# A change to a kernel

A Trainium2 kernel in raw Bass. Each change is traced through the code before it is run; then its result is given, and at the end why.

## The inputs

From the reference program:

~~~python
kernel_name = 'mk_decoder_preln_d1_seqx_r4_b651c7'
~~~

The reference program's inputs, by name, type and shape:

~~~text
x: float32 [8, 256, 256]
ctx_1024: float32 [8, 256, 256]
L0_attn_Wq: float32 [256, 256]
L0_attn_bq: float32 [256]
L0_attn_Wk: float32 [256, 256]
L0_attn_bk: float32 [256]
L0_attn_Wv: float32 [256, 256]
L0_attn_bv: float32 [256]
L0_attn_Wo: float32 [256, 256]
L0_attn_bo: float32 [256]
L0_xattn_wq_w: float32 [256, 256]
L0_xattn_wq_b: float32 [256]
L0_xattn_wk_w: float32 [256, 256]
L0_xattn_wk_b: float32 [256]
L0_xattn_wv_w: float32 [256, 256]
L0_xattn_wv_b: float32 [256]
L0_xattn_wc_w: float32 [256, 256]
L0_xattn_wc_b: float32 [256]
L0_ffn_Wr: float32 [256, 8]
L0_ffn_br: float32 [8]
L0_ffn_W1: float32 [8, 256, 1024]
L0_ffn_b1: float32 [8, 1024]
L0_ffn_W2: float32 [8, 1024, 256]
L0_ffn_b2: float32 [8, 256]
~~~

## The kernel

This version passes the check below. Parts that the changes do not touch are left out, as marked.

~~~python
from contextlib import ExitStack
import numpy as np
import concourse.bass as bass
from concourse import mybir
F32 = mybir.dt.float32
F16 = mybir.dt.float16
I32 = mybir.dt.int32
U32 = mybir.dt.uint32
ALU = mybir.AluOpType
ACT = mybir.ActivationFunctionType
AX = mybir.AxisListType
P = 128
BATCH, SEQ, D = 8, 256, 256
H, DH = 16, 16
KD = D // P
T = SEQ // P
NT = BATCH * T
# ... lines 18 to 20 left out
E, TOP, DFF = 8, 2, 1024
# ... lines 22 to 26 left out
ROWS = TOKENS + P
EPS = 1e-5
# ... lines 29 to 33 left out
U_SC = [u for u in range(4, S2_USES) if u not in U_RT]
U_WO, O_USES = 2, 3
# ... lines 36 to 46 left out
def routing_constants():
    e, p = np.arange(E), np.arange(P)[:, None]
    before = np.concatenate([e[None, :] < e[:, None], e[None, :] <= e[:, None]])
# ... lines 50 to 63 left out
def build(nc, x, ctxT, w_qkv, b_qkv, w_o, b_o, wx_q, wx_k, wx_v, wx_c, bx_q, bx_k, bx_v, bx_c,
          wr, br, w1, b1, w2, b2, cos, sin, cumsum_m, ident, rank_m, route_c, spare_x, spare_rows, rows, out):
    with ExitStack() as ctx:
        scope = ctx
        def sb(name, shape, dt=F32):
            return scope.enter_context(nc.sbuf_tensor(name, shape, dt))
        def sem(name):
            return ctx.enter_context(nc.semaphore(name))
        X = sb("X", [P, NT * D])
        wxq_sb = sb("wxq_sb", [P, KD, D])
        wxkv_sb = sb("wxkv_sb", [P, 2, KD, D])
        wxc_sb = sb("wxc_sb", [P, KD, D])
        bxq_sb = sb("bxq_sb", [P, KD])
        bxk_sb = sb("bxk_sb", [P, KD])
        bxv_sb = sb("bxv_sb", [P, KD])
        bxc_sb = sb("bxc_sb", [P, D])
        cum_sb = sb("cum_sb", [P, KD, D])
        wr_sb = sb("wr_sb", [P, KD, E])
        br_sb = sb("br_sb", [P, E])
        b1_sb = sb("b1_sb", [P, E * KF])
# ... lines 84 to 95 stand in the diff
        staged = [sb(f"staged{i}", [P, DFF]) for i in range(2)]
# ... lines 97 to 102 stand in the diff
        weights_in = [*staged, *(kv[:, c].rearrange("p k s -> p (k s)") for c in range(2))]
# ... lines 104 to 135 left out
        x3T = wxkv_sb[:, :, :, :].rearrange("p w k n -> p (w k n)").rearrange("p (k s) -> p k s", s=XC)
        cross = ctx.enter_context(ExitStack())
        scope = cross
        xn2 = sb("xn2", [P, TC, D])
        xT = sb("xT", [P, KD, XC])
        q_exp = sb("q_exp", [P, KD, XC])
        q_relu = sb("q_relu", [P, KD, XC])
        xn3 = sb("xn3", [P, TC, D])
        xs = sb("xs", [P, TC, 2 * D], F16)
        lg = sb("lg", [P, TC, E])
        best_v = sb("best_v", [P, TC, 8])
        best_e = sb("best_e", [P, TC, 8], U32)
# ... lines 148 to 205 left out
        s2_ps = [ctx.enter_context(nc.psum_tensor(f"s2_ps{i}", [P, 512], F32)) for i in range(2)]
# ... lines 207 to 226 left out
        ln_stats = sem("ln_stats")
        ln_mv = sem("ln_mv")
        var_ready = sem("var_ready")
        guess_ready = sem("guess_ready")
        newton_step = sem("newton_step")
        ln_rstd = sem("ln_rstd")
# ... lines 233 to 245 left out
        xb_ready = sem("xb_ready")
# ... lines 247 to 252 left out
        o_moved = sem("o_moved")
# ... lines 254 to 260 left out
        x_done = sem("x_done")
# ... lines 262 to 265 left out
        xc_normed = sem("xc_normed")
        x3_normed = sem("x3_normed")
        k_heads_ready = sem("k_heads_ready")
        ratio_ready = sem("ratio_ready")
        q_heads_ready = sem("q_heads_ready")
        mixed_ready = sem("mixed_ready")
        x3_high = sem("x3_high")
        x3_low = sem("x3_low")
        rows_stored = sem("rows_stored")
        x_stored = sem("x_stored")
        spare_stored = sem("spare_stored")
        best_found = sem("best_found")
        best_kept = sem("best_kept")
# ... lines 279 to 309 left out
        second_low_dve = sem("second_low_dve")
# ... lines 311 to 321 stand in the diff
            return n, bank, sum(u[3] == bank for u in X_ORDER[:n])
        def x_arrived(eng, what, c, part=0):
            n, bank, _ = x_use(what, c, part)
            eng.wait_ge(x_done, n + 1)
            return x_ps[bank], x_moved[bank]
# ... lines 327 to 340 stand in the diff
            return count if isinstance(count, int) else eng.to_reg(count)
        def seq_rows(b):
            return X[:, bass.ds(b % BATCH * (T * D), T * D)].rearrange("p (t d) -> p t d", t=T)
# ... lines 344 to 388 left out
        LN0, XN0 = BATCH + 1, T * (BATCH + 1)
        block = ctx.enter_context(nc.Block())
        @block.sync
        def _(sp):
# ... lines 393 to 431 left out
            def second_layer(u):
                place = second_place(u)
                if u >= len(weights_in):
                    second_split(sp, u - len(weights_in))
                elif place < KD:
                    sp.wait_ge(w_low, 2 * E - KD + place + 1)
                else:
                    for half in range(2):
                        n, _, _ = x_use("wc", place - KD, half)
# ... lines 441 to 456 stand in the diff
            second_layer(2)
            second_layer(4)
            second_layer(5)
            second_layer(3)
            store_x(1)
            store_rows(0)
            second_layer(6)
            store_x(2)
            sp.dma_start(route_sb[:, :], route_c).then_inc(route_loaded, 16)
            sp.dma_start(rank_sb[:, :], rank_m).then_inc(route_loaded, 16)
            second_layer(7)
            second_layer(8)
# ... lines 469 to 477 stand in the diff
                second_split(sp, u)
# ... lines 479 to 498 stand in the diff
                nc.gpsimd.tensor_tensor(newton[:, 0, c], guess[:, c], guess[:, c], ALU.mult).then_inc(newton_step, 1)
                pool.wait_ge(newton_step, 3 * n + 1)
                nc.gpsimd.tensor_tensor(newton[:, 1, c], newton[:, 0, c], var_eps[:, c], ALU.mult).then_inc(newton_step, 1)
                pool.wait_ge(half_set, 1)
# ... lines 503 to 509 stand in the diff
                if not isinstance(b, int) or b >= 2:
                    pool.wait_ge(pv_done, GROUPS * (b - 1) + 1)
                nc.gpsimd.tensor_tensor(v1[o][:, :, :, 0:DH], v_raw[:, :, :].rearrange("p t (h d) -> p t h d", d=DH),
                                        bqkv_sb[:, 2 * D:].rearrange("p (h d) -> p h d", d=DH).unsqueeze(1)
                                        .to_broadcast([P, T, H, DH]), ALU.add).then_inc(v_ready, 1)
            def low_parts(b, k):
# ... lines 516 to 518 left out
                dst = W1[:, bass.ds(b, 1), k, :, :]
                nc.gpsimd.tensor_tensor(dst[:, 0, 1, :], staged[k][:, :], dst[:, 0, 0, :],
                                        ALU.subtract).then_inc(w_low, 1)
            def add_output_bias(b):
                pool.wait_ge(wo_loaded, 32)
                pool.wait_ge(xn_ready, T * b + T)
                rows = seq_rows(b)
# ... lines 526 to 545 left out
            def shift(b, o, t):
                last_two = [s2_slot(b, U_SC[g]) for g in (PAIRS * t + PAIRS - 2, PAIRS * t + PAIRS - 1)]
                moved = [at(pool, n + 1) for _, n in last_two]
# ... lines 549 to 551 left out
                nc.gpsimd.tensor_scalar(q_stack[o][:, t, :, ROW_MAX], mx[:, t, :], -1.0, None,
                                        ALU.mult).then_inc(negm_ready, 1)
            def ratios(c):
                for m in range(KD):
                    pool.wait_ge(cum_moved, KD * c + m + 1)
# ... lines 557 to 573 stand in the diff
                nc.gpsimd.tensor_tensor(second_half(W2[:, :, :, 1, :], u), loaded_half(u), second_half(W2[:, :, :, 0, :], u),
                                        ALU.subtract).then_inc(w_low, 1)
# ... lines 576 to 582 stand in the diff
                    values(j + 1, 1 - o)
# ... lines 584 to 596 left out
                    low_parts(j + 2, 0)
# ... lines 598 to 604 stand in the diff
                    ratios(0)
# ... lines 606 to 612 left out
            def first_mixing(n):
# ... lines 614 to 620 left out
                if n == 3:
                    chunk_deviation(2, 2)
                    add_cross_bias(1)
# ... lines 624 to 635 stand in the diff
            pool.wait_ge(stacks_cleared, 3)
            nc.gpsimd.memset(k_stack[:, :, :, ROW_MAX:ROW_MAX + 1], 1.0).then_inc(consts_set, 1)
# ... lines 638 to 662 stand in the diff
            def gather(i, o, copies):
# ... lines 664 to 680 left out
            def add(i, o, copies):
                nc.gpsimd.tensor_copy(add_ids[o][:, :], block_rows[:, bass.ds(i, 1)]).then_inc(ids_copied, 1)
                copied, have, before = at(pool, copies + 1), at(pool, i + 1), at(pool, 16 * i)
# ... lines 684 to 703 left out
        def _(act):
# ... lines 705 to 720 left out
            def move_even_kT(b, o, r):
# ... lines 722 to 724 left out
                dst = kT[o][:, 8 * r:8 * r + 8, :].rearrange("p (a two) s -> p a two s", two=2)
                nc.scalar.copy(dst[0:64, :, 0, :], src[0:64]).then_inc(even_kT_moved, 1)
            def move_qmT(b, o, t):
                bank, _ = s2_slot(b, U_RT[t])
                act.wait_ge(s2_done, S2_USES * b + U_RT[t] + 1)
                src = s2_ps[bank][:, :].bitcast(F16).rearrange("p (a s) -> p a s", s=P)
# ... lines 731 to 744 left out
            def second_layer(u):
                place = second_place(u)
                high = second_half(W2[:, :, :, 0, :], u)
                act.wait_ge(w_loaded[place], 16 * second_loads(u))
                if u in DVE_HALVES:
                    nc.scalar.activation(high, loaded_half(u), ACT.Copy, scale=WSCALE).then_inc(w_high, 1)
                else:
                    nc.scalar.activation(loaded_half(u), loaded_half(u), ACT.Copy, scale=WSCALE).then_inc(w_scaled, 1)
                    act.wait_ge(w_scaled, 2 * E + pool_halves(u) + 1)
                    nc.scalar.copy(high, loaded_half(u)).then_inc(w_high, 1)
            def elu_parts(src, bias, exp, relu):
                nc.scalar.activation(exp, src, ACT.Exp, bias=bias)
                return nc.scalar.activation(relu, src, ACT.Relu, bias=bias)
            def key_parts(c):
                for m in range(KD):
# ... lines 760 to 762 left out
                    elu_parts(key_ps[c % 2][m], bxk_sb[:, m:m + 1], k_exp[c % 2][:, m, :], k_relu[c % 2][:, m, :]).then_inc(k_moved, 1)
            def move_xT(c):
                for k in range(KD):
# ... lines 766 to 794 stand in the diff
                        also(g + 1)
                also(0)
                if stages[0]:
# ... lines 798 to 810 stand in the diff
                    move_qmT(j + 1, 1 - o, 0)
# ... lines 812 to 841 left out
            def last_mixing(n):
# ... lines 843 to 853 left out
                if n == 10:
                    high_rows(0)
                    second_layer(2)
# ... lines 857 to 875 stand in the diff
            nc.scalar.activation(v_exp[:, :], v_gap[:, :], ACT.Exp).then_inc(gap_exp, 1)
            for u in range(10, 2 * E):
                second_layer(u)
# ... lines 879 to 896 left out
        def _(dve):
            def statistics(b):
                rows = seq_rows(b)
# ... lines 900 to 908 left out
            def normalise(b):
                rows = seq_rows(b)
# ... lines 911 to 938 left out
            def maxima(b, first, count):
                for g in range(first, first + count):
                    t, pair = divmod(g, PAIRS)
                    bank, _ = s2_slot(b, U_SC[g])
# ... lines 943 to 959 left out
            def residual(b):
                dve.wait_ge(wo_done, b + 1)
                dve.wait_ge(xb_ready, b + 1)
                rows = seq_rows(b)
                nc.vector.tensor_tensor(rows, o_ps[:, :].rearrange("p (t d) -> p t d", t=T), rows,
                                        ALU.add).then_inc(o_moved, 1)
            def second_low(u):
                dve.wait_ge(w_high, 2 * E + u + 1)
                nc.vector.scalar_tensor_tensor(second_half(W2[:, :, :, 1, :], u), loaded_half(u), WSCALE,
                                               second_half(W2[:, :, :, 0, :], u), ALU.mult,
                                               ALU.subtract).then_inc(second_low_dve, 1)
            def key_heads(c):
                for m in range(KD):
                    dve.wait_ge(k_moved, KD * c + m + 1)
                    nc.vector.scalar_tensor_tensor(k_exp[c % 2][:, m, :], k_exp[c % 2][:, m, :], 1.0, k_relu[c % 2][:, m, :],
                                                   ALU.min, ALU.add).then_inc(k_heads_ready, 1)
            def inverse_sums(c, m):
                dve.wait_ge(cum_done, KD * c + m + 1)
                nc.vector.reciprocal(kv[:, c, m, :], key_ps[c % 2][m]).then_inc(cum_moved, 1)
            def weighted_values(c):
                for m in range(KD):
                    dve.wait_ge(v_done, KD * c + m + 1)
                    dve.wait_ge(ratio_ready, KD * c + m + 1)
# ... lines 983 to 1039 stand in the diff
                        maxima(j + 1, first, count)
# ... lines 1041 to 1112 left out
            def first_mixing(n):
# ... lines 1114 to 1122 left out
                if n == 7:
                    chunk_statistics(2, 2)
                if n == 9:
                    normalise_chunk(2, 2)
# ... lines 1127 to 1132 stand in the diff
                    chunk_statistics(3, 0)
                    normalise_chunk(3, 0)
                if n == 6:
# ... lines 1136 to 1141 stand in the diff
                nc.vector.memset(heads[0:64, :, 1, :], 0.0).then_inc(keys_cleared, 1)
                nc.vector.memset(heads[64:128, :, 0, :], 0.0).then_inc(keys_cleared, 1)
            dve.sem_inc(o_moved, 1)
# ... lines 1145 to 1147 left out
            dve.wait_ge(wqkv_loaded, 64)
# ... lines 1149 to 1175 stand in the diff
            nc.vector.tensor_tensor(oh[:, :, :, :], top_e[:, :, :].unsqueeze(3).to_broadcast(by_choice),
                                    const("experts").unsqueeze(1).unsqueeze(1).to_broadcast(by_choice),
                                    ALU.is_equal).then_inc(routed, 1)
            dve.wait_ge(routed, 1)
            nc.vector.tensor_tensor(oh_any[:, 0:NT, :], oh[:, 0], oh[:, 1], ALU.add).then_inc(choices_ready, 1)
            dve.wait_ge(gap_exp, 1)
            nc.vector.tensor_scalar(v_sum[:, :], v_exp[:, :], 1.0, None, ALU.add).then_inc(routed, 1)
# ... lines 1183 to 1199 left out
            nc.vector.tensor_tensor(bounds_of[:, :, :], const("before").rearrange("p (w e) -> p w e", e=E),
                                    expert_blocks[:, :].unsqueeze(1).to_broadcast([P, 2 * E, E]), ALU.mult).then_inc(routed, 1)
# ... lines 1202 to 1219 left out
            nc.vector.scalar_tensor_tensor(pos[:, :], block_f[:, :], float(-P), place[:, :], ALU.mult, ALU.add).then_inc(routed, 1)
# ... lines 1221 to 1227 stand in the diff
                nc.vector.tensor_tensor(pos_oh[q], const("positions").unsqueeze(1).to_broadcast([P, 8, P]),
                                        pos[:, j].unsqueeze(2).to_broadcast([P, 8, P]), ALU.is_equal).then_inc(pos_ready, 1)
            dve.wait_ge(gates_split, 2)
            for w in range(2):
                nc.vector.tensor_tensor(table[:, :, 1 + w, :], table[:, :, 0, :],
                                        gate_parts[:, w, :].unsqueeze(2).to_broadcast(by_block), ALU.mult).then_inc(table_ready, 1)
            dve.wait_ge(table_ready, 2)
            for k in range(TOP):
                tiles = table[:, k * NT:(k + 1) * NT, 0, :]
                nc.vector.tensor_tensor(tiles, tiles, const("tokens").unsqueeze(2).to_broadcast([P, NT, NB]),
                                        ALU.mult).then_inc(table_ready, 1)
# ... lines 1239 to 1245 stand in the diff
            nc.vector.reduce_sum(owner[:, :], reached[:, :, :], AX.X).then_inc(routed, 1)
# ... lines 1247 to 1315 left out
        def _(pe):
# ... lines 1317 to 1371 left out
            def key_scores(b, o, g):
                quad, kt = divmod(g, T)
                if g == 0:
                    for u in U_RT:
                        s2_arrived(b, u)
                    pe.wait_ge(v_moved, KD * NC)
                if g >= 2:
                    pe.wait_ge(exp_done, GROUPS * b + g - 1)
                for n in range(4):
                    h = 4 * quad + n
                    last = nc.tensor.matmul(s_ps[g % 2][:, n, :], kT[o][:, h, kt * P:(kt + 1) * P],
                                            qmT[:, h // 2, :], start=True, stop=True)
                last.then_inc(scores_ready, 1)
# ... lines 1385 to 1406 left out
            def project_features(dst, m, w, rhs):
                for k in range(KD):
                    last = nc.tensor.matmul(dst, w[:, k, m * P:(m + 1) * P], rhs[:, k, :], start=(k == 0), stop=(k == KD - 1))
                return last
# ... lines 1411 to 1428 left out
            def x_bank(what, c, part=0):
                _, bank, before = x_use(what, c, part)
                if before > 0:
                    pe.wait_ge(x_moved[bank], before)
                elif bank == 0:
                    pe.wait_ge(s1_moved, S1_USES * BATCH)
                elif bank <= 2:
                    pe.wait_ge(s2_moved[bank - 1], S2_USES // 2 * BATCH)
                else:
# ... lines 1438 to 1470 stand in the diff
                s1, s2, s3 = stages
                def probabilities(g):
                    if s3:
                        weigh_values(j, o, g)
                        if g + 2 < GROUPS:
                            key_scores(j, o, g + 2)
                    also(g + 1)
                def s2_scores(first, count):
                    if s2:
                        row_scores(j + 1, 1 - o, first, count)
# ... lines 1481 to 1491 stand in the diff
                    project(j + 2, U_QK[0], 0, 0, 2 * D)
                probabilities(0)
# ... lines 1494 to 1509 left out
                probabilities(7)
                if s2:
# ... lines 1512 to 1520 stand in the diff
                    transpose_shifted(j + 1, 1 - o, 1)
                if s1:
# ... lines 1523 to 1562 left out
            def last_mixing(n):
# ... lines 1564 to 1566 left out
                if n in (2, 3):
                    project_mixture(0, n - 2)
                if n in (4, 5):
# ... lines 1570 to 1578 stand in the diff
            pe.wait_ge(consts_set, 3)
            iterations(pe, step, (first_keys, last_keys), (first_mixing, last_mixing))
            def transpose_both(what, c):
# ... lines 1582 to 1600 stand in the diff
            rank_flat = s2_ps[0][:, 0:(NT + 1) * E]
# ... lines 1602 to 1606 left out
            pe.wait_ge(table_ready, 2 + TOP)
# ... lines 1608 to 1638 left out
            def second_layer(i, o, e):
                w = W2[:, bass.ds(e, 1), :, :, :]
                if not isinstance(i, int) or i >= 2:
                    pe.wait_ge(y_ready, i - 1)
                for k in range(KF):
                    if k % (KF // 2) == 0:
                        pe.wait_ge(lo_split, 2 * i + k // (KF // 2) + 1)
                    for n, (wp, hp) in enumerate(PASSES):
                        last = nc.tensor.matmul(y_ps[o], (hid_hi, hid_lo)[hp][o][:, k, :], w[:, 0, k, wp, :],
                                                start=(k + n == 0), stop=(n == 2 and k == KF - 1))
                last.then_inc(second_done, 1)
# ... lines 1650 to 1672 left out
    halves = head_halves()
# ... lines 1674 to 1695 left out
    rows = nc.dram_tensor("rows", (ROWS, 2 * D), F16, kind="Internal").ap()
    out = nc.dram_tensor("out_0", (ROWS, D), F32, kind="ExternalOutput").ap()
    build(nc, rows=rows, out=out, **args)
    got = run_bass_kernel_spmd(nc, [arrays], core_ids=[0]).results[0]["out_0"]
    return got[:TOKENS].reshape(BATCH, SEQ, D)
~~~

## The check

Each version is built for the chip and then run in the instruction-level simulator with its race detector on. The run must end, and the outputs must be finite and agree with the reference within bounds. A version can fail by a data race, a semaphore race, a deadlock, NaN or inf, wrong values, a read of memory that it has not written, or a refusal by the build. The simulator fills memory that was never written with NaN and refuses most reads of bytes that still belong to an earlier tile. The race detector takes semaphore waits and drains, with what follows from them, as order. Queue order serves between TensorE's matmuls and transposes, except in the row-tile case below; on another engine it does not order a compute instruction's write after an earlier compute instruction's read, whatever the distance. It also counts as data races, when nothing orders them, two engines on one PSUM bank and 32-partition quadrant, reads included; two matmuls from different row tiles of one tiling mode into one bank and quadrant; and two Pool instructions in which different Q7 cores both read or both write the same 16 partitions, the cores being counted from each operand's start partition. A wait on an engine's compute instruction covers its earlier compute instructions. Most reads of SBUF or PSUM bytes last written under another tensor's name are refused, padding included.

## Change 1, to the kernel above

~~~diff
--- before.py
+++ after.py
@@ -84,12 +84,12 @@
         id_sb = sb("id_sb", [P, P])
         id16 = sb("id16", [P, P], F16)
         stats = sb("stats", [P, 4, 6])
-        mv = sb("mv", [P, 4, 2])
+        mv = sb("mv", [P, 2 * 4, 2])
         var_eps = sb("var_eps", [P, 4])
         minus_half = sb("minus_half", [P, 4])
         guess = sb("guess", [P, 4])
         newton = sb("newton", [P, 3, 4])
-        rstd = sb("rstd", [P, 4])
+        rstd = sb("rstd", [P, 2 * 4])
         top_v = sb("top_v", [P, TOP, NT])
         top_e = sb("top_e", [P, TOP, NT])
         W1 = sb("W1", [P, E, KD, 2, DFF], F16)
@@ -97,6 +97,8 @@
         XC = 4 * P
         NC = TOKENS // XC
         TC = XC // P
+        PIECES = [*((c * TC, TC) for c in range(NC - 1)), *((NT - n * T, T) for n in (2, 1))]
+        NP = len(PIECES)
         below = ctx.enter_context(ExitStack())
         scope = below
         kv = sb("kv", [P, NC, KD, XC])
@@ -311,11 +313,12 @@
         X_ORDER = [("xT", 0, 0, 0), ("xT", 0, 1, 0), ("q", 0, 0, 0), ("q", 0, 1, 0), ("xT", 1, 0, 0), ("xT", 1, 1, 0),
                    ("q", 1, 0, 0), ("q", 1, 1, 0),
                    ("xT", 2, 0, 1), ("xT", 2, 1, 2), ("wc", 0, 0, 0), ("wc", 0, 1, 1), ("q", 2, 0, 2), ("q", 2, 1, 0),
-                   ("wc", 1, 0, 1), ("wc", 1, 1, 2), ("x3T", 0, 0, 0), ("x3T", 0, 1, 1),
-                   ("logits", 0, 0, 2), ("wc", 2, 0, 5), ("wc", 2, 1, 6), ("xT", 3, 0, 3), ("xT", 3, 1, 4),
-                   ("q", 3, 0, 0), ("q", 3, 1, 1), ("x3T", 1, 0, 2), ("x3T", 1, 1, 5), ("logits", 1, 0, 6),
-                   ("wc", 3, 0, 3), ("wc", 3, 1, 4), ("x3T", 2, 0, 0), ("x3T", 2, 1, 1), ("logits", 2, 0, 2),
-                   ("x3T", 3, 0, 5), ("x3T", 3, 1, 6), ("logits", 3, 0, 3)]
+                   ("wc", 1, 0, 1), ("wc", 1, 1, 2), ("x3T", 0, 0, 0), ("x3T", 0, 1, 1), ("xT", 3, 0, 3), ("xT", 3, 1, 4),
+                   ("logits", 0, 0, 2), ("q", 3, 0, 0), ("q", 3, 1, 1), ("wc", 2, 0, 5), ("wc", 2, 1, 6),
+                   ("xT", 4, 0, 3), ("xT", 4, 1, 4), ("q", 4, 0, 2), ("q", 4, 1, 0), ("x3T", 1, 0, 1), ("x3T", 1, 1, 5),
+                   ("wc", 3, 0, 6), ("logits", 1, 0, 3), ("wc", 4, 0, 4), ("x3T", 2, 0, 2), ("x3T", 2, 1, 0),
+                   ("logits", 2, 0, 1), ("x3T", 3, 0, 5), ("x3T", 3, 1, 6), ("logits", 3, 0, 2),
+                   ("x3T", 4, 0, 3), ("x3T", 4, 1, 4), ("logits", 4, 0, 0)]
         def x_use(what, c, part=0):
             n = [u[:3] for u in X_ORDER].index((what, c, part))
             bank = X_ORDER[n][3]
@@ -327,14 +330,37 @@
         def x_left(eng, what, c, part=0):
             _, bank, before = x_use(what, c, part)
             eng.wait_ge(x_moved[bank], before + 1)
-        LN_ORDER = [(2, 0), (2, 1), (2, 2), (3, 0), (2, 3), (3, 1), (3, 2), (3, 3)]
+        LN_ORDER = [(2, 0), (2, 1), (2, 2), (2, 3), (3, 0), (3, 1), (2, 4), (3, 2), (3, 3), (3, 4)]
+        def ln_use(which, c):
+            n = LN_ORDER.index((which, c))
+            base, before = n % 2 * 4, sum(PIECES[p][1] for _, p in LN_ORDER[:n])
+            return n, before, slice(base, base + PIECES[c][1])
+        def tiles_to(c):
+            return sum(PIECES[c])
+        def beside(c):
+            n = PIECES[c][1]
+            return slice(n, 2 * n) if c == NP - 1 else slice(0, n)
+        def tokens_beside(c):
+            return slice(beside(c).start * P, beside(c).stop * P)
+        SHARERS = NP - 2
+        def mixing_rows(c):
+            return xn2[:, beside(c), :]
         def normalised(which, c):
-            return xn2 if which == 2 or c == NC - 2 else xn3
+            return mixing_rows(c) if which == 2 or c == NC - 2 else xn3[:, beside(c), :]
         def row_parts(c):
             return q_relu[:, :, :].rearrange("p k s -> p (k s)").bitcast(F16).rearrange(
-                "p (t d) -> p t d", t=TC) if c == NC - 2 else xs
+                "p (t d) -> p t d", t=TC) if c == NC - 2 else xs[:, beside(c), :]
         def chunk_rows(c):
-            return X[:, c * TC * D:(c + 1) * TC * D].rearrange("p (t d) -> p t d", d=D)
+            first, n = PIECES[c]
+            return X[:, first * D:(first + n) * D].rearrange("p (t d) -> p t d", d=D)
+        def dram_rows(array, c):
+            first, n = PIECES[c]
+            return array[first * P:(first + n) * P, :].rearrange("(t p) d -> p t d", p=P)
+        def mixture(c, m):
+            first, n = PIECES[c]
+            return kv[:, first // TC, m, first % TC * P:(first % TC + n) * P]
+        def halves(c):
+            return range(PIECES[c][1] // 2)
         def s2_slot(b, u):
             return u % 2, S2_USES // 2 * b + u // 2
         def at(eng, count):
@@ -441,16 +467,15 @@
                         sp.wait_ge(x_done, n + 1)
                 sp.dma_start(loaded_half(u), second_half(w2.rearrange("e (k p) n -> p e k n", p=P), u)).then_inc(w_loaded[place], 16)
             def store_x(c):
-                for half in range(2):
+                for half in halves(c):
                     x_left(sp, "wc", c, half)
-                sp.dma_start(out[c * XC:(c + 1) * XC, :].rearrange("(t p) d -> p t d", p=P), chunk_rows(c)).then_inc(x_stored, 16)
+                sp.dma_start(dram_rows(out, c), chunk_rows(c)).then_inc(x_stored, 16)
             def store_rows(c):
                 sp.wait_ge(x3_high, c + 1)
                 sp.wait_ge(x3_low, c + 1)
                 if c == NC - 2:
                     sp.wait_ge(rows_stored, 16 * c)
-                sp.dma_start(rows[c * XC:(c + 1) * XC, :].rearrange("(t p) d -> p t d", p=P),
-                             row_parts(c)[:, :, :]).then_inc(rows_stored, 16)
+                sp.dma_start(dram_rows(rows, c), row_parts(c)).then_inc(rows_stored, 16)
             second_layer(0)
             second_layer(1)
             store_x(0)
@@ -469,9 +494,11 @@
             store_rows(1)
             second_layer(9)
             store_x(3)
+            store_x(4)
             store_rows(2)
             second_layer(10)
             store_rows(3)
+            store_rows(4)
             for u in range(11, 2 * E):
                 second_layer(u)
             for u in range(2 * E - len(weights_in), 2 * E):
@@ -479,20 +506,20 @@
             sp.dma_start(b2_sb[:, :, :].rearrange("p e n -> p (e n)"),
                          b2.rearrange("e n -> (e n)").partition_broadcast(P)).then_inc(b2_loaded, 16)
             sp.wait_ge(spare_stored, 32)
-            sp.wait_ge(x_stored, 16 * NC)
-            sp.wait_ge(rows_stored, 16 * NC)
+            sp.wait_ge(x_stored, 16 * NP)
+            sp.wait_ge(rows_stored, 16 * NP)
             sp.wait_ge(added, 16 * NB)
         CROSS_LOADS, KEYS_LOADS = 7 * 16, 5 * 16
         @block.gpsimd
         def _(pool):
             nc.gpsimd.memset(minus_half[:, :], -0.5).then_inc(half_set, 1)
             pool.wait_ge(half_set, 1)
-            def inverse_deviation(n, tiles, stats_done):
-                c = slice(0, tiles)
+            def inverse_deviation(n, stats_done, of):
+                c = slice(0, of.stop - of.start)
                 stats_done, halved = at(pool, stats_done), at(pool, 3 * n + 2)
                 pool.wait_ge(half_set, 1)
                 pool.wait_ge(ln_mv, stats_done)
-                nc.gpsimd.tensor_scalar(var_eps[:, c], mv[:, c, 1], EPS, None, ALU.add).then_inc(var_ready, 1)
+                nc.gpsimd.tensor_scalar(var_eps[:, c], mv[:, of, 1], EPS, None, ALU.add).then_inc(var_ready, 1)
                 pool.wait_ge(var_ready, n + 1)
                 nc.gpsimd.tensor_tensor(guess[:, c], var_eps[:, c], minus_half[:, c], ALU.pow).then_inc(guess_ready, 1)
                 pool.wait_ge(guess_ready, n + 1)
@@ -503,7 +530,7 @@
                 pool.wait_ge(newton_step, halved)
                 nc.gpsimd.tensor_scalar(newton[:, 2, c], newton[:, 1, c], -0.5, 1.5, ALU.mult, ALU.add).then_inc(newton_step, 1)
                 pool.wait_ge(newton_step, 3 * n + 3)
-                nc.gpsimd.tensor_tensor(rstd[:, c], guess[:, c], newton[:, 2, c], ALU.mult).then_inc(ln_rstd, 1)
+                nc.gpsimd.tensor_tensor(rstd[:, of], guess[:, c], newton[:, 2, c], ALU.mult).then_inc(ln_rstd, 1)
             def values(b, o):
                 for u in U_V:
                     pool.wait_ge(s1_moved, S1_USES * b + u + 1)
@@ -557,17 +584,17 @@
                     nc.gpsimd.tensor_tensor(kv[:, c, m, :], k_exp[c % 2][:, m, :], kv[:, c, m, :],
                                             ALU.mult).then_inc(ratio_ready, 1)
             def chunk_deviation(which, c):
-                n = LN_ORDER.index((which, c))
-                inverse_deviation(LN0 + n, TC, XN0 + TC * (n + 1))
+                n, before, of = ln_use(which, c)
+                inverse_deviation(LN0 + n, XN0 + before + PIECES[c][1], of)
             def add_cross_bias(c):
                 pool.wait_ge(cross_loaded, CROSS_LOADS)
-                pool.wait_ge(xc_normed, TC * c + TC)
-                nc.gpsimd.tensor_tensor(chunk_rows(c), chunk_rows(c), bxc_sb[:, :].unsqueeze(1).to_broadcast([P, TC, D]),
+                pool.wait_ge(xc_normed, tiles_to(c))
+                nc.gpsimd.tensor_tensor(chunk_rows(c), chunk_rows(c), bxc_sb[:, :].unsqueeze(1).to_broadcast([P, PIECES[c][1], D]),
                                         ALU.add).then_inc(xc_ready, 1)
             def mix(c):
                 for m in range(KD):
                     pool.wait_ge(q_heads_ready, KD * c + m + 1)
-                    nc.gpsimd.tensor_tensor(kv[:, c, m, :], q_exp[:, m, :], kv[:, c, m, :],
+                    nc.gpsimd.tensor_tensor(mixture(c, m), q_exp[:, m, tokens_beside(c)], mixture(c, m),
                                             ALU.mult).then_inc(mixed_ready, 1)
             def second_low(u):
                 pool.wait_ge(w_high, 2 * E + u + 1)
@@ -576,7 +603,7 @@
             def low_rows(c):
                 pool.wait_ge(x3_high, c + 1)
                 rows_of = row_parts(c)
-                nc.gpsimd.tensor_tensor(rows_of[:, :, D:], normalised(3, c)[:, :, :], rows_of[:, :, 0:D], ALU.subtract).then_inc(x3_low, 1)
+                nc.gpsimd.tensor_tensor(rows_of[:, :, D:], normalised(3, c), rows_of[:, :, 0:D], ALU.subtract).then_inc(x3_low, 1)
             def step(j, o, stages, also):
                 also(0)
                 if stages[1]:
@@ -598,7 +625,7 @@
                 if stages[1]:
                     shift(j + 1, 1 - o, 1)
                 if stages[0]:
-                    inverse_deviation(j + 3, T, T * (j + 3) + T)
+                    inverse_deviation(j + 3, T * (j + 3) + T, slice(0, T))
                 also(3)
             def first_keys(n):
                 if n == 2:
@@ -624,12 +651,15 @@
             def last_mixing(n):
                 if n == 0:
                     mix(1)
+                    chunk_deviation(2, 3)
                 if n == 1:
                     add_cross_bias(2)
                     second_low(0)
                     chunk_deviation(3, 0)
                 if n == 2:
+                    add_cross_bias(3)
                     mix(2)
+                    chunk_deviation(3, 1)
                     second_low(2)
             for stack in (*q_stack, k_stack):
                 nc.gpsimd.memset(stack[:, :, :, ROW_MAX:ROW_MAX + DH], 0.0).then_inc(stacks_cleared, 1)
@@ -638,25 +668,27 @@
             for i in range(2):
                 nc.gpsimd.memset(v1[i][:, :, :, DH:], 1.0).then_inc(consts_set, 1)
             pool.wait_ge(consts_set, 3)
-            inverse_deviation(0, T, T)
+            inverse_deviation(0, T, slice(0, T))
             pool.wait_ge(wqkv_loaded, 64)
             iterations(pool, step, (first_keys, last_keys), (first_mixing, last_mixing))
-            chunk_deviation(2, 3)
             low_rows(0)
-            add_cross_bias(3)
-            chunk_deviation(3, 1)
+            chunk_deviation(2, 4)
             mix(3)
+            add_cross_bias(4)
+            low_rows(1)
+            mix(4)
             chunk_deviation(3, 2)
-            low_rows(1)
+            chunk_deviation(3, 3)
+            chunk_deviation(3, 4)
+            low_rows(2)
+            low_rows(3)
+            low_rows(4)
             second_low(4)
-            chunk_deviation(3, 3)
-            low_rows(2)
             second_low(6)
-            low_rows(3)
             for u in (*range(8, 12), 14, 15):
                 second_low(u)
-            pool.wait_ge(rows_stored, 16 * NC)
-            pool.wait_ge(x_stored, 16 * NC)
+            pool.wait_ge(rows_stored, 16 * NP)
+            pool.wait_ge(x_stored, 16 * NP)
             pool.wait_ge(spare_stored, 32)
             pool.wait_ge(experts_ready, 2)
             pool.wait_ge(ids_ready, 1)
@@ -766,29 +798,29 @@
                     src, moved = x_arrived(act, "xT", c, k)
                     if c == 0 and k == 0:
                         act.wait_ge(lo_ready, 3 * T * BATCH)
-                    nc.scalar.copy(xT[:, k, :], src).then_inc(moved, 1)
+                    nc.scalar.copy(xT[:, k, tokens_beside(c)], src[:, 0:PIECES[c][1] * P]).then_inc(moved, 1)
             def query_parts(c):
                 act.wait_ge(cross_loaded, CROSS_LOADS)
                 for m in range(KD):
                     src, moved = x_arrived(act, "q", c, m)
                     if c > 0:
                         act.wait_ge(mixed_ready, KD * c)
-                    elu_parts(src, bxq_sb[:, m:m + 1], q_exp[:, m, :], q_relu[:, m, :]).then_inc(moved, 1)
+                    elu_parts(src[:, 0:PIECES[c][1] * P], bxq_sb[:, m:m + 1], q_exp[:, m, tokens_beside(c)], q_relu[:, m, tokens_beside(c)]).then_inc(moved, 1)
             def move_x3T(c):
                 for k in range(KD):
                     src, moved = x_arrived(act, "x3T", c, k)
                     if c > 0 and k == 0:
                         x_arrived(act, "logits", c - 1)
-                    nc.scalar.copy(x3T[:, k, :], src).then_inc(moved, 1)
+                    nc.scalar.copy(x3T[:, k, tokens_beside(c)], src[:, 0:PIECES[c][1] * P]).then_inc(moved, 1)
             def high_rows(c):
-                act.wait_ge(x3_normed, TC * c + TC)
+                act.wait_ge(x3_normed, tiles_to(c))
                 if c == NC - 2:
-                    act.wait_ge(q_heads_ready, KD * NC)
+                    act.wait_ge(q_heads_ready, KD * NP)
                 elif c > 0:
                     act.wait_ge(rows_stored, 16 * min(c, NC - 2))
-                nc.scalar.copy(row_parts(c)[:, :, 0:D], normalised(3, c)[:, :, :]).then_inc(x3_high, 1)
+                nc.scalar.copy(row_parts(c)[:, :, 0:D], normalised(3, c)).then_inc(x3_high, 1)
             def step(j, o, stages, also):
-                def s3(*groups):
+                def probabilities(*groups):
                     for g in groups:
                         if stages[2]:
                             exponentials(j, g)
@@ -798,13 +830,13 @@
                     move_xnT(j + 2)
                 if stages[1]:
                     move_even_kT(j + 1, 1 - o, 1)
-                s3(0, 1)
+                probabilities(0, 1)
                 if stages[0]:
                     first_layer(j + 2, 0)
-                s3(2, 3, 4)
+                probabilities(2, 3, 4)
                 if stages[0]:
                     high_parts(j + 2, o, 0)
-                s3(5, 6, 7)
+                probabilities(5, 6, 7)
                 if stages[0]:
                     high_parts(j + 2, o, 1)
                 if stages[1]:
@@ -857,19 +889,23 @@
             act.wait_ge(consts_set, 3)
             iterations(act, step, (first_keys, last_keys), (first_mixing, last_mixing))
             act.wait_ge(o_moved, 1 + O_USES * BATCH)
+            move_xT(3)
+            query_parts(3)
+            move_xT(4)
             second_layer(3)
-            move_xT(3)
-            second_layer(4)
-            query_parts(3)
+            query_parts(4)
             move_x3T(1)
             high_rows(1)
-            second_layer(5)
+            second_layer(4)
             move_x3T(2)
             high_rows(2)
+            move_x3T(3)
+            high_rows(3)
+            second_layer(5)
+            move_x3T(4)
+            high_rows(4)
             second_layer(6)
             second_layer(7)
-            move_x3T(3)
-            high_rows(3)
             second_layer(8)
             second_layer(9)
             act.wait_ge(gap_ready, 1)
@@ -983,57 +1019,59 @@
                     nc.vector.scalar_tensor_tensor(kv[:, c, m, :], key_ps[c % 2][m], bxv_sb[:, m:m + 1], kv[:, c, m, :],
                                                    ALU.add, ALU.mult).then_inc(v_moved, 1)
             def chunk_statistics(which, c):
-                n = LN_ORDER.index((which, c))
+                _, before, of = ln_use(which, c)
                 if which == 3:
-                    for half in range(2):
+                    for half in halves(c):
                         x_left(dve, "wc", c, half)
-                for t in range(TC):
+                for t in range(PIECES[c][1]):
                     nc.vector.bn_stats(stats[:, t, :], chunk_rows(c)[:, t, :]).then_inc(ln_stats, 1)
-                for t in range(TC):
-                    dve.wait_ge(ln_stats, XN0 + TC * n + t + 1)
-                    nc.vector.bn_aggr(mv[:, t, :], stats[:, t, :]).then_inc(ln_mv, 1)
+                for t in range(PIECES[c][1]):
+                    dve.wait_ge(ln_stats, XN0 + before + t + 1)
+                    nc.vector.bn_aggr(mv[:, of.start + t, :], stats[:, t, :]).then_inc(ln_mv, 1)
             def normalise_chunk(which, c):
-                n = LN_ORDER.index((which, c))
+                n, _, of = ln_use(which, c)
                 dst, normed = normalised(which, c), (xc_normed if which == 2 else x3_normed)
                 if which == 2 and c == 0:
                     dve.wait_ge(s1_done, S1_USES * BATCH)
                 elif which == 2:
-                    x_arrived(dve, "xT", c - 1, KD - 1)
+                    x_arrived(dve, "xT", min(c, SHARERS) - 1, KD - 1)
                 elif c == NC - 2:
-                    x_arrived(dve, "xT", NC - 1, KD - 1)
+                    x_arrived(dve, "xT", NP - 1, KD - 1)
                 elif c > 0:
-                    last = c - 1 if c < NC - 1 else NC - 3
+                    last = 0 if c == 1 else 1
                     x_arrived(dve, "x3T", last, KD - 1)
                     dve.wait_ge(x3_low, last + 1)
                 dve.wait_ge(ln_rstd, LN0 + n + 1)
-                for t in range(TC):
-                    nc.vector.tensor_scalar(dst[:, t, :], chunk_rows(c)[:, t, :], mv[:, t, 0:1], rstd[:, t:t + 1],
+                for t in range(PIECES[c][1]):
+                    i = of.start + t
+                    nc.vector.tensor_scalar(dst[:, t, :], chunk_rows(c)[:, t, :], mv[:, i, 0:1], rstd[:, i:i + 1],
                                             ALU.subtract, ALU.mult).then_inc(normed, 1)
             def query_heads(c):
                 for m in range(KD):
                     x_left(dve, "q", c, m)
-                    nc.vector.scalar_tensor_tensor(q_exp[:, m, :], q_exp[:, m, :], 1.0, q_relu[:, m, :],
+                    nc.vector.scalar_tensor_tensor(q_exp[:, m, tokens_beside(c)], q_exp[:, m, tokens_beside(c)], 1.0, q_relu[:, m, tokens_beside(c)],
                                                    ALU.min, ALU.add).then_inc(q_heads_ready, 1)
             def cross_residual(c):
                 dve.wait_ge(xc_ready, c + 1)
-                for half in range(2):
+                for half in halves(c):
                     src, moved = x_arrived(dve, "wc", c, half)
                     part = chunk_rows(c)[:, 2 * half:2 * half + 2, :]
                     nc.vector.tensor_tensor(part, src.rearrange("p (t d) -> p t d", t=2), part, ALU.add).then_inc(moved, 1)
             def choose(c):
                 src, moved = x_arrived(dve, "logits", c)
-                nc.vector.tensor_tensor(lg[:, :, :], src[:, 0:TC * E].rearrange("p (t e) -> p t e", e=E),
-                                        br_sb[:, :].unsqueeze(1).to_broadcast([P, TC, E]), ALU.add).then_inc(moved, 1)
+                first, n = PIECES[c]
+                nc.vector.tensor_tensor(lg[:, 0:n, :], src[:, 0:n * E].rearrange("p (t e) -> p t e", e=E),
+                                        br_sb[:, :].unsqueeze(1).to_broadcast([P, n, E]), ALU.add).then_inc(moved, 1)
                 x_left(dve, "logits", c)
-                for t in range(TC):
+                for t in range(n):
                     nc.vector.max(best_v[:, t, :], lg[:, t, :]).then_inc(best_found, 1)
-                for t in range(TC):
-                    dve.wait_ge(best_found, 2 * TC * c + t + 1)
+                for t in range(n):
+                    dve.wait_ge(best_found, 2 * first + t + 1)
                     nc.vector.max_index(best_e[:, t, :], best_v[:, t, :], lg[:, t, :]).then_inc(best_found, 1)
-                dve.wait_ge(best_found, 2 * TC * c + 2 * TC)
-                tiles = slice(c * TC, (c + 1) * TC)
-                nc.vector.tensor_copy(top_v[:, :, tiles], best_v[:, :, 0:TOP].rearrange("p t k -> p k t")).then_inc(best_kept, 1)
-                nc.vector.tensor_copy(top_e[:, :, tiles], best_e[:, :, 0:TOP].rearrange("p t k -> p k t")).then_inc(best_kept, 1)
+                dve.wait_ge(best_found, 2 * first + 2 * n)
+                tiles = slice(first, first + n)
+                nc.vector.tensor_copy(top_v[:, :, tiles], best_v[:, 0:n, 0:TOP].rearrange("p t k -> p k t")).then_inc(best_kept, 1)
+                nc.vector.tensor_copy(top_e[:, :, tiles], best_e[:, 0:n, 0:TOP].rearrange("p t k -> p k t")).then_inc(best_kept, 1)
             def step(j, o, stages, also):
                 def s2_max(first, count):
                     if stages[1]:
@@ -1127,6 +1165,10 @@
                 if n == 10:
                     query_heads(1)
             def last_mixing(n):
+                if n == 0:
+                    chunk_statistics(2, 3)
+                if n == 2:
+                    normalise_chunk(2, 3)
                 if n == 3:
                     cross_residual(0)
                 if n == 4:
@@ -1136,6 +1178,7 @@
                     query_heads(2)
                 if n == 7:
                     cross_residual(1)
+                    chunk_statistics(3, 1)
                     second_low(1)
             for i in range(2):
                 heads = kT[i][:, :, :].rearrange("p h s -> p (h s)").bitcast(F32).rearrange("p (a two s) -> p a two s", two=2, a=PAIRS)
@@ -1149,27 +1192,31 @@
             dve.wait_ge(consts_set, 3)
             iterations(dve, step, (first_keys, last_keys), (first_mixing, last_mixing))
             dve.wait_ge(o_moved, 1 + O_USES * BATCH)
-            chunk_statistics(2, 3)
+            chunk_statistics(2, 4)
+            query_heads(3)
+            normalise_chunk(2, 4)
+            normalise_chunk(3, 1)
+            cross_residual(2)
+            chunk_statistics(3, 2)
+            query_heads(4)
             second_low(3)
-            normalise_chunk(2, 3)
-            cross_residual(2)
             choose(0)
-            chunk_statistics(3, 1)
-            normalise_chunk(3, 1)
-            query_heads(3)
-            chunk_statistics(3, 2)
-            second_low(5)
             normalise_chunk(3, 2)
-            choose(1)
             cross_residual(3)
             chunk_statistics(3, 3)
+            choose(1)
+            cross_residual(4)
+            normalise_chunk(3, 3)
+            chunk_statistics(3, 4)
+            choose(2)
+            normalise_chunk(3, 4)
+            second_low(5)
+            choose(3)
+            choose(4)
             second_low(7)
-            normalise_chunk(3, 3)
-            choose(2)
-            choose(3)
             dve.wait_ge(route_loaded, 32)
-            dve.wait_ge(best_kept, 2 * NC)
-            dve.wait_ge(x3_low, NC - 1)
+            dve.wait_ge(best_kept, 2 * NP)
+            dve.wait_ge(x3_low, SHARERS)
             by_choice = [P, TOP, NT, E]
             nc.vector.tensor_tensor(v_gap[:, :], top_v[:, 1, :], top_v[:, 0, :], ALU.subtract).then_inc(gap_ready, 1)
             nc.vector.memset(oh_any[:, NT, :], 0.0).then_inc(choices_ready, 1)
@@ -1221,7 +1268,7 @@
             by_block = [P, TOP * NT, NB]
             nc.vector.tensor_tensor(table[:, :, 0, :], const("blocks")[:, 0:NB].unsqueeze(1).to_broadcast(by_block),
                                     block_f[:, :].unsqueeze(2).to_broadcast(by_block), ALU.is_equal).then_inc(routed, 1)
-            dve.wait_ge(x_stored, 16 * NC)
+            dve.wait_ge(x_stored, 16 * NP)
             dve.wait_ge(routed, 16)
             def position_rows(q):
                 j = slice(q * 8, q * 8 + 8)
@@ -1239,7 +1286,7 @@
             for q in range(TOP * NT // 8):
                 position_rows(q)
             by_expert = [P, NB + 1, E]
-            dve.wait_ge(rows_stored, 16 * NC)
+            dve.wait_ge(rows_stored, 16 * NP)
             nc.vector.tensor_tensor(reached[:, :, :], const("blocks").unsqueeze(2).to_broadcast(by_expert),
                                     bounds[:, E:].unsqueeze(1).to_broadcast(by_expert), ALU.is_ge).then_inc(routed, 1)
             dve.wait_ge(routed, 17)
@@ -1438,33 +1485,34 @@
                     pe.wait_ge(exp_done, GROUPS * BATCH)
                 return x_ps[bank]
             def transpose_rows(what, c, k):
-                src, normed = (xn2, xc_normed) if what == "xT" else (normalised(3, c), x3_normed)
-                pe.wait_ge(normed, TC * c + TC)
+                src, normed = normalised(2 if what == "xT" else 3, c), (xc_normed if what == "xT" else x3_normed)
+                pe.wait_ge(normed, tiles_to(c))
                 bank = x_bank(what, c, k)
-                for t in range(TC):
+                for t in range(PIECES[c][1]):
                     last = nc.tensor.transpose(bank[:, t * P:(t + 1) * P], src[:, t, k * P:(k + 1) * P], id_sb[:, :])
                 last.then_inc(x_done, 1)
             def project_queries(c, m):
                 pe.wait_ge(cross_loaded, CROSS_LOADS)
                 for k in range(KD):
                     x_left(pe, "xT", c, k)
-                project_features(x_bank("q", c, m), m, wxq_sb, xT).then_inc(x_done, 1)
+                project_features(x_bank("q", c, m)[:, 0:PIECES[c][1] * P], m, wxq_sb, xT[:, :, tokens_beside(c)]).then_inc(x_done, 1)
             def project_mixture(c, half):
                 pe.wait_ge(mixed_ready, KD * c + KD)
                 bank = x_bank("wc", c, half)
                 for t in range(2):
                     rows_of = slice((2 * half + t) * P, (2 * half + t + 1) * P)
                     for k in range(KD):
-                        last = nc.tensor.matmul(bank[:, t * D:(t + 1) * D], kv[:, c, k, rows_of], wxc_sb[:, k, :],
+                        last = nc.tensor.matmul(bank[:, t * D:(t + 1) * D], mixture(c, k)[:, rows_of], wxc_sb[:, k, :],
                                                 start=(k == 0), stop=(k == KD - 1))
                 last.then_inc(x_done, 1)
             def router_values(c):
                 for k in range(KD):
                     x_left(pe, "x3T", c, k)
                 bank = x_bank("logits", c)
-                for t in range(TC):
+                rows_of = x3T[:, :, tokens_beside(c)]
+                for t in range(PIECES[c][1]):
                     for k in range(KD):
-                        last = nc.tensor.matmul(bank[:, t * E:(t + 1) * E], x3T[:, k, t * P:(t + 1) * P],
+                        last = nc.tensor.matmul(bank[:, t * E:(t + 1) * E], rows_of[:, k, t * P:(t + 1) * P],
                                                 wr_sb[:, k, :], start=(k == 0), stop=(k == KD - 1))
                 last.then_inc(x_done, 1)
             def step(j, o, stages, also):
@@ -1481,11 +1529,10 @@
                 also(0)
                 if s1:
                     transpose_xn(j + 2)
-                if s3:
-                    key_scores(j, o, 0)
                 if s2:
                     transpose_stack(j + 1, k_stack, U_KT[1], 1)
                 if s3:
+                    key_scores(j, o, 0)
                     key_scores(j, o, 1)
                 s2_scores(0, 2)
                 if s1:
@@ -1512,9 +1559,10 @@
                     transpose_shifted(j + 1, 1 - o, 0)
                 if s1:
                     project(j + 2, U_V[0], 0, 2 * D, D)
+                s2_scores(14, 2)
+                if s1:
                     project(j + 2, U_V[1], 1, 2 * D, D)
                 also(9)
-                s2_scores(14, 2)
                 if s3:
                     project_out(j, 0)
                 if s2:
@@ -1570,9 +1618,9 @@
                     project_queries(2, n - 4)
                 if n in (6, 7):
                     project_mixture(1, n - 6)
-                if n == 8:
+                if n in (8, 9):
                     for k in range(KD):
-                        transpose_rows("x3T", 0, k)
+                        transpose_rows(*(("x3T", 0), ("xT", 3))[n - 8], k)
             pe.wait_ge(keys_cleared, 4)
             pe.wait_ge(x0_loaded, 32)
             pe.wait_ge(id16_ready, 1)
@@ -1582,19 +1630,23 @@
                 for k in range(KD):
                     transpose_rows(what, c, k)
             def project_both(project, c):
-                for part in range(2):
+                for part in halves(c) if project == project_mixture else range(KD):
                     project(c, part)
             router_values(0)
+            project_both(project_queries, 3)
             project_both(project_mixture, 2)
-            transpose_both("xT", 3)
-            project_both(project_queries, 3)
+            transpose_both("xT", 4)
+            project_both(project_queries, 4)
             transpose_both("x3T", 1)
+            project_both(project_mixture, 3)
             router_values(1)
-            project_both(project_mixture, 3)
+            project_both(project_mixture, 4)
             transpose_both("x3T", 2)
             router_values(2)
             transpose_both("x3T", 3)
             router_values(3)
+            transpose_both("x3T", 4)
+            router_values(4)
             pe.wait_ge(route_loaded, 32)
             pe.wait_ge(choices_ready, 2)
             any_flat = oh_any[:, :, :].rearrange("p t e -> p (t e)")
~~~

### Trace

1. The hunks in order.
- Buffers: `mv` grows from 4 to 8 tiles, `rstd` from 4 to 8 columns.
- `PIECES`, `NP`: (0,4), (4,4), (8,4), (12,2), (14,2); NP is 5 and the last chunk is split.
- `X_ORDER`: new sequence and bank numbers for x_ps banks 0 to 6, semaphores `x_done` and `x_moved`.
- `LN_ORDER` has ten entries. New helpers include `ln_use`, `tiles_to`, `beside`, `mixture` and `halves`.
- SP: stores per piece, counts 16*NP.
- Pool: `inverse_deviation` takes a slice; `chunk_deviation`, `add_cross_bias` and `mix` are per piece; last step and tail reordered.
- ACT: copies and ELU parts per piece; `s3` renamed; tail reordered.
- DVE: statistics, normalise, heads, residual and choice per piece; last step and tail reordered.
- PE: transposes and projections per piece; key_scores, s2_scores(14, 2) and the tail moved.

2. Piece addressing. Pieces 3 and 4 have 256 tokens each. `beside(3)` is 0:2 and `beside(4)` is 2:4, so tokens are 0:256 and 256:512. `mixture(3, m)` is kv[:, 3, m, 0:256], and `mixture(4, m)` is kv[:, 3, m, 256:512] because 14 // 4 is 3 and 14 % 4 is 2. `halves` gives one half for each, matching one "wc" entry each. Reads and writes meet on the same halves. The growth is 32 + 16 bytes per partition, too small to need a sum. This closes.

3. Layer-norm counts. The sums before each entry are 0, 4, 8, 12, 14, 18, 22, 24, 28, 30. DVE issues (2,3) at n 0, (3,0), (3,1) at n 7, then (2,4), (3,2), (3,3), (3,4). Pool's `chunk_deviation` calls have the same order. For (2,4), `before` is 22 and `XN0 + 22 + 2` is met by its second bn_aggr. The indices agree.

4. Does `stats` get overwritten before the previous bn_aggr has read it? Statistics (3,1) have no normalise before (2,4). Between them stands `dve.wait_ge(o_moved, 1 + O_USES * BATCH)`, that is 25. DVE's own residual of batch 7 supplies the last increment, and a wait on an engine's compute instruction covers its earlier compute instructions. Elsewhere a normalise stands between, waiting on `ln_rstd`, which follows the aggregate. The mv bases alternate 0 and 4; (2,4) reuses base 0 after (3,0), under the same o_moved wait. No race appears here.

5. Rows buffers. `normalise_chunk(2, 4)` writes xn2 tiles 2:4 after `x_arrived(dve, "xT", min(c, SHARERS) - 1, KD - 1)`, which is xT 2, the last reader of those tiles. (2,3) writes 0:2 under the same wait. (3,2) overwrites all of xn2 after xT 4, whose x_done count also covers xT 3. For xn3, pieces 3 and 4 wait for x3T 1 and `x3_low` 2. These close.

6. Does PE issue in X_ORDER? The printed last step gives wc 0, q 2, wc 1, x3T 0, xT 3. The tail gives logits 0, q 3, wc 2, xT 4, q 4, x3T 1, wc 3, logits 1, wc 4, x3T 2, logits 2, x3T 3, logits 3, x3T 4, logits 4. This matches the list entry for entry, so each `x_done` count names the right use.

7. Bank waits are next. `x_bank` quotes `if before > 0: pe.wait_ge(x_moved[bank], before)`, with before the number of earlier uses of that bank. xT 3 takes banks 3 and 4 for the first time, so it waits for exp_done. Its call at n 9 comes after `probabilities(7)`, and ACT's exponentials do not need xT 3. For its source it waits `xc_normed` 14, which DVE supplies at n 2. No stall there.

8. Bank 2 by hand:
- use 1: ("xT", 2, 1), moved by ACT;
- use 2: ("q", 2, 0), moved by ACT;
- use 3: ("wc", 1, 1), moved by DVE;
- use 4: ("logits", 0, 0), moved by DVE in `choose(0)`;
- use 5: ("q", 4, 0).

So `project_queries(4, 0)` calls `x_bank("q", 4, 0)`, which has before = 4 and waits `x_moved[2]` >= 4. The fourth increment comes from `choose`'s `tensor_tensor(lg[:, 0:n, :], ...).then_inc(moved, 1)` for c = 0.

9. Where does DVE issue `choose(0)`? The tail reads `chunk_statistics(2, 4)`, `query_heads(3)`, `normalise_chunk(2, 4)`, `normalise_chunk(3, 1)`, `cross_residual(2)`, `chunk_statistics(3, 2)`, `query_heads(4)`, `second_low(3)`, `choose(0)`. `query_heads(4)` starts with `x_left(dve, "q", c, m)`: for m = 0 this is bank 2, a wait for `x_moved[2]` >= before + 1 = 5. Increment 5 is ACT's, in `query_parts(4)`, and comes after `x_arrived(act, "q", 4, 0)`, hence after PE's `x_done` for q 4 part 0.

10. The chain is closed on paper:
- PE stands at q 4 part 0 with x_moved[2] = 3, needing 4.
- The missing increment is in choose(0), behind query_heads(4) on DVE.
- query_heads(4) needs x_moved[2] = 5, from ACT.
- ACT's query_parts(4) needs x_done for q 4, from PE.

Could another increment reach bank 2 first? The uses after q 4 on bank 2 are x3T 2 and logits 3, both later on PE. The printed tail holds choose(0) once, and a second call would spoil the best_found counts. DVE runs its stream in order, and the Trainium skill's PSUM page calls VectorE's queue strict FIFO, so nothing lets choose(0) pass the wait.

11. Does anything stop the engines before that point? q 3 uses banks 0 and 1. ACT's `query_parts(3)` waits mixed_ready 6, from mix(2) in Pool's last step. wc 2 uses fresh banks 5 and 6. xT 4 reuses banks 3 and 4 once move_xT(3) has left them, and needs xc_normed 16 from normalise (2,4), reached on DVE. Pool's deviation (2,4) follows low_rows(0), whose x3_high is met. cross_residual(2) needs xc_ready 3 and wc 2, both available. DVE therefore reaches query_heads(4), and PE reaches q 4.

12. The remaining places, briefly. The passing order had ("q", 3) on banks 0 and 1, away from logits 0. The new logits 1 (bank 3), wc 4 (bank 4) and x3T 3 (banks 5, 6) follow evacuations issued earlier on their engines, but the stall precedes them. Stores wait 16 * NP = 80 for five stores each, which agrees. The unprinted lines of ACT's step might still use the old name `s3`; nothing printed shows that.

13. Weighing. The only fault found is the cycle PE q 4, DVE query_heads(4) before choose(0), ACT query_parts(4), back to PE. It does not depend on timing. No race or uninitialised read was found ahead of it. The forecast is that the run stops with these engines waiting on `x_moved[2]` and `x_done`.

Verdict before the run: it deadlocks (chance of passing: 3 in 100).

### Result

The version failed with a data race.

~~~text
RaceCondition: Single-core race (core 0)
READ(X) without proper synchronization with prior op WRITE(X) which is DVE instruction #387, but this READ is only synchronized with DVE instructions through #386.
Prior Instruction I-2900 : DVE TensorTensor wait:S[xb_ready]>=7 out=[dt.float32@X_set+3072:[[4096, 128], [1, 512]]] in=[dt.float32@o_ps_set:[[512, 128], [1, 512]], dt.float32@X_set+3072:[[4096, 128], [1, 512]]] op=AluOpType.add  update:S[o_moved]++1
Current Instruction I-2911 : DVE BNStats out=[dt.float32@stats_set:[[24, 128], [1, 6]]] in=[dt.float32@X_set+3072:[[4096, 128], [1, 256]]]  update:S[ln_stats]++1
~~~

## Trying a fix

DVE #387, `residual(6)` (`xb_ready` >= 7), writes X from 3072 = 6 * 512. The added `chunk_statistics(2, 3)` at n 0 reads tile 12, also 3072, with DVE synchronized only through #386. Step 4's `o_moved` wait comes later. After the initial increment and three per batch, batch 6 ends at 22; waiting there orders the read and leaves the call in place.

Step 8 to 10's cycle also holds: `choose(0)` must precede `query_heads(4)`. A third is likely, resting on left-out `second_split`: SP's `second_layer(8)` waits for Pool's `second_low(4)`, now behind `low_rows(3)`, hence `high_rows(3)`, which needs `rows_stored` 32 from `store_rows(1)` behind that load. Moving `second_low(4)` before `low_rows(3)` cuts it without reordering SP's stores or the w_low sequence.

~~~diff
--- before.py
+++ after.py
@@ -682,7 +682,7 @@
             chunk_deviation(3, 4)
             low_rows(2)
+            second_low(4)
             low_rows(3)
             low_rows(4)
-            second_low(4)
             second_low(6)
             for u in (*range(8, 12), 14, 15):
@@ -1167,4 +1167,5 @@
             def last_mixing(n):
                 if n == 0:
+                    dve.wait_ge(o_moved, 1 + O_USES * (BATCH - 1))
                     chunk_statistics(2, 3)
                 if n == 2:
@@ -1199,7 +1200,7 @@
             cross_residual(2)
             chunk_statistics(3, 2)
+            choose(0)
             query_heads(4)
             second_low(3)
-            choose(0)
             normalise_chunk(3, 2)
             cross_residual(3)
~~~

The wait for 22 covers `residual(6)`, and batch 7's uses of `o_ps` follow it. With `choose(0)` first, `x_moved[2]` reaches 4 before q 4 needs it, and the `best_found` order stays. `second_low(4)` needs only ACT's earlier `second_layer(4)`, so SP can reach `store_rows(1)`. No buffer grows. The other tail waits close when followed in order. The remaining risk is a left-out line of the last step or of `second_split`, or a race that the first stop hid. Chance of passing: 80 in 100.

The patched version passed the check.

The pass confirms that the race is gone and that no later fault stops this version; it was not run on a chip. The wait cures the race. The two moves were not tested alone: the one of `choose(0)` breaks a cycle that the printed lines show, while the one of `second_low(4)` rests on the left-out body of `second_split`. They change the order: `query_heads(4)` and `second_low(3)` now stand behind `choose(0)`, and `low_rows(3)` and `low_rows(4)` behind `second_low(4)`.

## Why change 1 failed

The rule comes from the message and the check: even between two VectorE instructions, a read needs a wait or a drain that covers the earlier write. The Trainium skill's VectorE page agrees that the DRAIN does not make this safe, but it also measured that one intervening DVE op removes the stale read. The printed lines do not settle how many DVE ops lie between, so harm on a chip is unclear.
Before the change the values that `residual(6)` wrote to these rows were first read in the tail, behind `dve.wait_ge(o_moved, 1 + O_USES * BATCH)`.

The trace in hindsight. Step 4 visited the place and asked only about `stats` and `mv` being overwritten. It never asked who last wrote the `X` rows that (2, 3) reads before the wait for 25. Step 13's "No race or uninitialised read was found ahead of it" rested on this. Mapping tiles 12 and 13 to batch 6, and looking for an `o_moved` wait in `last_mixing`, would have shown the gap.
The cycle of steps 8 to 10 recounts correctly. No run reached it, since the race stopped the failing version first, and the patched version has `choose(0)` ahead of `query_heads(4)`. Step 13's forecast of where the run stops was false, since it left the race out.
Step 12 passed the stores on their counts alone and did not ask about their order on SP, where `second_layer(8)` stands before `store_rows(1)`. Whether that order closes a cycle depends on `second_split`, whose body is not printed, and no run tested it.

To carry over. When a read is moved earlier, as here from a tail into a pipelined loop step, find the write that last filled its bytes and the wait or drain at the new place that covers that write, even when reader and writer are both on VectorE.
